# A change to a kernel

A Trainium2 kernel in raw Bass. Each change is traced through the code before it is run; then its result is given, and at the end why.

## The inputs

From the reference program:

~~~python
kernel_name = 'mk_cond_seq_d1_seqx_r2_a3c5b6'
~~~

The reference program's inputs, by name, type and shape:

~~~text
x: float32 [2, 2048, 576]
cond_1152: float32 [2, 576]
L0_cond_w_mod: float32 [576, 3456]
L0_cond_b_mod: float32 [3456]
L0_cond_w_qkv: float32 [576, 1728]
L0_cond_b_qkv: float32 [1728]
L0_cond_g_q: float32 [36]
L0_cond_g_k: float32 [36]
L0_cond_w_proj: float32 [576, 576]
L0_cond_b_proj: float32 [576]
L0_cond_w1: float32 [576, 2304]
L0_cond_b1: float32 [2304]
L0_cond_w2: float32 [2304, 576]
L0_cond_b2: float32 [576]
~~~

## The kernel

This version passes the check below. Parts that the changes do not touch are left out, as marked.

~~~python
import concourse.bass as bass
import numpy as np
from concourse import mybir
from contextlib import ExitStack
F32 = mybir.dt.float32
F32R = mybir.dt.float32r
F16 = mybir.dt.float16
BF16 = mybir.dt.bfloat16
I32 = mybir.dt.int32
ALU = mybir.AluOpType
ACT = mybir.ActivationFunctionType
AX = mybir.AxisListType
B, N, H = 2, 2048, 576
NH = 16
HD = H // NH
MLP = 4 * H
EPS = 1e-6
P = 128
KF = H // P
KT = H - KF * P
KC = KF + 1
CH = 512
TPC = CH // P
NCH = N // CH
NT = N // P
GH = 4
NG = NH // GH
GW = GH * HD
QK = 2 * GH
VW = 2 * HD + 1
VP = VW + 1
RW = HD + 1
RP = RW + 1
SW = 3 * HD + 1
SP = 112
FT = MLP // P
HALF = H // 2
WS = 64.0
STEPS = NT // 2
UNITS = GH * NCH
# ... lines 41 to 46 stand in the diff
    shape[axis] = n
    return v.broadcast_to(shape)
class Cut:
    def __init__(self, w, bias, out, cols, thirds=False):
        self.w, self.bias, self.out, self.cols, self.thirds = w, bias, out, cols, thirds
    def part(self, p0, p1, slot, c0):
        row = self.out[p0:p1, slot, :]
# ... lines 54 to 58 left out
class Cutter:
    PIECE = KC * H
    STAGE = PIECE + 2 * H
    def __init__(self, nc, ctx, tag, stage, mats, w2=None, w2s=None):
        sem = lambda n: ctx.enter_context(nc.semaphore(tag + n))
        self.nc, self.mats, self.w2, self.w2s = nc, mats, w2, w2s
# ... lines 65 to 70 left out
        self.count = len(self.pieces) + len(self.lots)
# ... lines 72 to 81 left out
    def loads(self, n):
# ... lines 83 to 85 left out
    def load(self, sp, n):
        s = n % self.bufs
        if n >= self.bufs:
            sp.wait_ge(self.low, n - self.bufs + 1)
        if n >= len(self.pieces):
            a, m, words, _, _ = self.lot(n)
            sp.dma_start(words.rearrange("p (f n) -> p f n", n=H),
                         self.w2[a * P:(a + m) * P, :].rearrange("(f p) n -> p f n", p=P)).then_inc(self.landed[s], 16)
            return
        m, c0 = self.pieces[n]
        sp.dma_start(self.staged(s)[:, 0:KF, :], m.w[0:KF * P, c0:c0 + H].rearrange("(k p) n -> p k n", p=P)).then_inc(self.landed[s], 16)
        for half in range(2):
            sp.dma_start(self.staged(s)[half * KT:(half + 1) * KT, KF, :], m.w[KF * P:H, c0:c0 + H]).then_inc(self.landed[s], 16)
        if m.bias is not None:
            for row in (64, 96):
                sp.dma_start(self.biases[row:row + 1, s, :], m.bias[c0:c0 + H].unsqueeze(0)).then_inc(self.landed[s], 16)
    def wait_landed(self, eng, n):
        eng.wait_ge(self.landed[n % self.bufs], 16 * sum(self.loads(q) for q in range(n % self.bufs, n + 1, self.bufs)))
    def cut_high(self, act, n):
        self.wait_landed(act, n)
        if n >= len(self.pieces):
            _, _, words, high, _ = self.lot(n)
            act.activation(high, words, ACT.Copy, scale=WS).then_inc(self.high, 1)
            return
        (m, c0), s = self.pieces[n], n % self.bufs
        x = self.staged(s)
        for k in range(KF):
            act.activation(m.part(0, P, k, c0), m.grouped(x[:, k, :]), ACT.Copy, scale=WS)
        act.activation(m.part(0, KT, 8, c0), m.grouped(x[0:KT, KF, :]), ACT.Copy, scale=WS)
        if m.bias is not None:
            act.wait_ge(self.blank, 1)
            act.activation(m.part(0, KT, 9, c0), m.grouped(x[0:KT, KF, :]), ACT.Copy, scale=WS)
            act.activation(m.part(64, 65, 9, c0), m.grouped(self.biases[64:65, s, :]), ACT.Copy, scale=WS)
            act.activation(self.bias_hi[96:97, s, :], self.biases[96:97, s, :], ACT.Copy, scale=WS)
        act.activation(self.tails[KT:P, s, :], x[KT:P, KF, :], ACT.Copy, scale=WS).then_inc(self.high, 1)
# ... lines 121 to 124 left out
    def cut_low(self, dve, n):
        def lower(out, src, hi):
            return self.nc.vector.scalar_tensor_tensor(out=out, in0=src, scalar=WS, in1=hi, op0=ALU.mult, op1=ALU.subtract)
        self.wait_landed(dve, n)
        dve.wait_ge(self.high, n + 1)
        if n >= len(self.pieces):
            _, _, words, high, low = self.lot(n)
            lower(low, words, high).then_inc(self.low, 1)
            return
        (m, c0), s = self.pieces[n], n % self.bufs
        x = self.staged(s)
        for k in range(KF):
            lower(m.part(0, P, KF + k, c0), m.grouped(x[:, k, :]), m.part(0, P, k, c0))
        last = lower(m.part(KT, P, 8, c0), m.grouped(x[KT:P, KF, :]), m.grouped(self.tails[KT:P, s, :]))
        if m.bias is not None:
            last = lower(m.part(96, 97, 9, c0), m.grouped(self.biases[96:97, s, :]), m.grouped(self.bias_hi[96:97, s, :]))
        last.then_inc(self.low, 1)
def modulation(nc, keep, c, w_mod, b_mod, g_q, g_k, b2, gates_dram, w_qkv):
    with ExitStack() as ctx:
        sb = lambda n, s, d: ctx.enter_context(nc.sbuf_tensor(n, s, d))
        sem = lambda n: ctx.enter_context(nc.semaphore(n))
# ... lines 146 to 150 left out
        rows = sb("rows", [B, 4, KC * P], F32)
# ... lines 152 to 159 left out
        cutter = Cutter(nc, ctx, "q_", sb("stage", [P, 3, Cutter.STAGE], F32), [w_qkv])
# ... lines 161 to 164 left out
        ident_zero, gates_ready, gates_stored = sem("ident_zero"), sem("gates_ready"), sem("gates_stored")
# ... lines 166 to 183 left out
        def _(act):
            act.dma_start(brow[:, :, :].rearrange("b v n -> b (v n)"), bcast(b_mod, 0, B)).then_inc(small_loaded, 16)
            act.dma_start(b2row[:, :], bcast(b2, 0, B)).then_inc(small_loaded, 16)
            act.dma_start(gain2[:, 0, :], bcast(g_q, 0, P)).then_inc(small_loaded, 16)
            act.dma_start(gain2[:, 1, :], bcast(g_k, 0, P)).then_inc(small_loaded, 16)
            act.wait_ge(zeroed, 1)
            act.wait_ge(c_loaded, 16 * 2 * B)
            act.activation(eT[:, :, :], cT[:, :, :], ACT.Exp, scale=-1.0).then_inc(exp_ready, 1)
            for n in range(cutter.count):
                cutter.cut_high(act, n)
        @block.gpsimd
# ... lines 195 to 215 stand in the diff
            dve.wait_ge(exp_ready, 1)
            nc.vector.tensor_scalar_add(rT[:, :, :], eT[:, :, :], 1.0).then_inc(silu_step, 1)
            dve.wait_ge(silu_step, 1)
            nc.vector.reciprocal(eT[:, :, :], rT[:, :, :]).then_inc(silu_step, 1)
            dve.wait_ge(silu_step, 2)
            nc.vector.tensor_tensor(sT[:, :, :], cT[:, :, :], eT[:, :, :], ALU.mult).then_inc(silu_ready, 1)
# ... lines 222 to 273 left out
def split_products(xhi, xlo, w, tokens, cols, bias=True):
    for k in range(KF):
        yield xhi[:, k, tokens], w[:, k, cols]
        yield xhi[:, k, tokens], w[:, KF + k, cols]
        yield xlo[:, k, tokens], w[:, k, cols]
    yield xhi[:, KF, tokens], w[:, 8, cols]
    if bias:
# ... lines 281 to 287 stand in the diff
        xf = x.rearrange("b n h -> (b n) h")
        mv = sb("mv", [P, TPC, 2], F32)
# ... lines 290 to 292 left out
        total = sb("total", [P, TPC * QK], F32)
# ... lines 294 to 300 left out
        txc = sb("txc", [P, QK, HD], F32)
        ttotal = sb("ttotal", [P, QK], F32)
# ... lines 303 to 311 stand in the diff
            size = lambda tensors: sum(-(-int(np.prod(shape[1:])) * (2 if d == F16 else 4) // 32) * 32 for _, shape, d in tensors)
            pad = max(map(size, sets)) - size(sets[-1])
# ... lines 314 to 321 left out
        xin, y, aff, stk, raw, xc, p, plo, *_ = overlaid(
# ... lines 323 to 327 left out
            [("p", [P, NP, 2 * CH], F32),
             ("plo", [P, NP, 2 * CH], F32R)])
        sq = raw[:, :, 0:2 * GW]
        ps = ctx.enter_context(nc.psum_tensor("at_ps", [P, 8, 512], F32))
# ... lines 332 to 338 stand in the diff
        xt_ready, aff_ready, xhi_ready, xlo_ready = sem("xt"), sem("aff"), sem("xhi"), sem("xlo")
        qkv_ready, raw_ready = sem("qkv"), sem("raw")
        v_ready, total_ready, xc_ready, sq_ready, ssq_ready, msq_ready, hrstd_ready = (
            sem("v"), sem("total"), sem("xc"), sem("sq"), sem("ssq"), sem("msq"), sem("hrstd"))
# ... lines 343 to 349 stand in the diff
        g_scores, g_max, g_diag, g_row, g_done = sem("g_scores"), sem("g_max"), sem("g_diag"), sem("g_row"), sem("g_done")
        block = ctx.enter_context(nc.Block())
        @block.sync
        def _(sp):
            with sp.Fori(0, B) as b:
                with sp.Fori(0, NCH) as j:
                    J = b * NCH + j
                    sp.wait_ge(y_ready, J + 1)
                    sp.wait_ge(x_loaded, 16 * J + 16)
# ... lines 359 to 368 stand in the diff
                v = v32[:, bass.ds(part * NT, NT), h, :]
                gate = lambda n: pool.tensor_tensor(pgate[:, n:n + 1], keep.eps[:, 0:1], keep.eps[:, 0:1], ALU.add)
                pool.wait_ge(pv_done, done * STEPS + 1)
# ... lines 372 to 374 left out
                pool.wait_ge(vh_ready, it * GH + h + 1)
                gate(1)
                pool.tensor_tensor(v16[:, h % 2, :, RW:VW], v, v16[:, h % 2, :, 0:HD], ALU.subtract).then_inc(head_ready, 1)
            with pool.Fori(0, B) as b:
# ... lines 379 to 384 left out
                for j in range(NCH):
                    C = b * NCH + j
# ... lines 387 to 393 left out
                with pool.Fori(0, NG - 1) as g:
                    it = b * NG + g
                    for h in range(GH):
                        for qc in range(NCH):
                            X = (b * (NG - 1) + g) * NT + h * NCH + qc
# ... lines 399 to 410 left out
        def _(act):
# ... lines 412 to 418 left out
            def tile_high(X):
                act.wait_ge(t_yg, X)
                act.wait_ge(t_tq, X)
                act.copy(tstk[:, :, 1:1 + HD], txc[:, :, :]).then_inc(t_high, 1)
            def tile_high_again():
                act.copy(tstk[:, 0:GH, 1 + 2 * HD:SW], txc[:, 0:GH, :])
                act.copy(tstk[:, GH:QK, 1 + HD:1 + 2 * HD], txc[:, GH:QK, :]).then_inc(t_high, 1)
            def tile_store(X, part, tile):
                act.wait_ge(t_tq, X + 1)
                act.copy(qkT[0:SW, bass.ds(part * QK, QK), bass.ds(tile * P, P)],
# ... lines 429 to 436 stand in the diff
                    if s == LAG and not first:
                        keep_oT(unit)
                    act.wait_ge(scores_ready, n + 1)
                    act.wait_ge(pv_done, n + 1 - NP + 1 if not first or s >= NP else unit * STEPS + 1)
# ... lines 441 to 444 left out
                    X, part = cut
# ... lines 446 to 460 left out
            with act.Fori(0, B) as b:
# ... lines 462 to 473 left out
                for j in range(NCH + 1):
                    C = b * NCH + j
# ... lines 476 to 491 left out
                    if j >= 1:
# ... lines 493 to 495 left out
                        part, heads = stk[:, (j - 1) % 2, :, :, :], xc[:, (j - 1) % 2, :, :, :]
# ... lines 497 to 500 left out
                def group(g, part, cut):
                    it = b * NG + g
                    X = (b * (NG - 1) + g) * NT
# ... lines 504 to 516 left out
        def _(dve):
            def low_parts(unit, u, first=False, cut=None):
                for s in range(STEPS):
                    n, X = unit * STEPS + s, cut
                    if cut is not None and s == 3:
                        dve.wait_ge(t_raw, X + 1)
                        nc.vector.tensor_reduce(ttotal[:, :], traw[:, :, :], AX.X, ALU.add).then_inc(t_total, 1)
                    if cut is not None and s == 7:
                        dve.wait_ge(t_rstd, X + 1)
                        nc.vector.scalar_tensor_tensor(out=txc[:, :, :], in0=txc[:, :, :], scalar=HD ** 0.5, in1=bcast(tssq[:, 1, :], 2, HD),
                                                       op0=ALU.mult, op1=ALU.mult).then_inc(t_yn, 1)
# ... lines 528 to 535 stand in the diff
                        tile_low(X)
                    if s == 3:
                        dve.wait_ge(t_total, X + 1)
                        dve.wait_ge(t_high, 2 * X + 1)
                        nc.vector.scalar_tensor_tensor(out=txc[:, :, :], in0=bcast(ttotal[:, :], 2, HD), scalar=-1.0 / HD, in1=traw[:, :, :],
                                                       op0=ALU.mult, op1=ALU.add).then_inc(t_xc, 1)
                    if s == 5:
                        dve.wait_ge(t_sq, X + 1)
                        nc.vector.tensor_reduce(tssq[:, 0, :], traw[:, :, :], AX.X, ALU.add).then_inc(t_ssq, 1)
                    if s == 7:
                        dve.wait_ge(t_yn, X + 1)
                        nc.vector.tensor_tensor(txc[:, 0:GH, :], txc[:, 0:GH, :], bcast(keep.gain[:, :], 1, GH), ALU.mult).then_inc(t_yg, 1)
            def tile_low(X):
                dve.wait_ge(t_high, 2 * X)
# ... lines 550 to 570 stand in the diff
            with dve.Fori(0, B) as b:
                xt = lambda j, i: xin[:, bass.ds((j % 2) * TPC + i, 1), :].rearrange("p a n -> p (a n)")
                def stats_of(J, j):
                    dve.wait_ge(x_loaded, 16 * (J + 2))
# ... lines 575 to 592 left out
                def low_x(J, j):
                    for k in range(KC):
                        rows = P if k < KF else KT
# ... lines 596 to 614 left out
                for j in range(NCH + 1):
                    C = b * NCH + j
# ... lines 617 to 631 left out
                    if j >= 1:
                        dve.wait_ge(hrstd_ready, C)
                        a = (j - 1) % 2
                        heads = xc[:, a, :, :, :].rearrange("p i e d -> p (i e) d")
# ... lines 636 to 640 left out
                        part = stk[:, a, :, :, :]
# ... lines 642 to 648 left out
                def group(g, part, cut):
                    it = b * NG + g
                    X = (b * (NG - 1) + g) * NT
                    with dve.If(dve_unsafe > 0):
                        with dve.Fori(0, GH * NT) as n:
# ... lines 654 to 657 left out
                            dve.wait_ge(g_max, G + 2)
                            nc.vector.tensor_scalar(diag[:, :], keep.ident16[:, :], nmax[:, 0:1], None, ALU.mult).then_inc(g_diag, 1)
                            dve.wait_ge(g_row, G + 1)
                            nc.vector.tensor_copy(qkT[0:1, bass.ds(part * QK + h, 1), bass.ds(i * P, P)].rearrange("p a n -> p (a n)"),
                                                  ps[0:1, 4, 0:P]).then_inc(g_done, 1)
                        dve.nop()
                    low_parts(it * UNITS, 0, True, X if cut else None)
                    with dve.Fori(1, UNITS) as u:
# ... lines 666 to 672 stand in the diff
        @block.tensor
        def _(pe):
            def scores(unit, part, h, qc, s):
                pe.wait_ge(exp_done, unit * STEPS + s + 1)
# ... lines 677 to 682 left out
            def sums(unit, h, s):
                pe.wait_ge(plo_ready, unit * STEPS + s + 1)
                for a in range(2):
# ... lines 686 to 689 left out
                    last = nc.tensor.matmul(acc[0:RW, bass.ds((unit % 2) * CH, CH)],
                                            vr[:, h % 2, 2 * s + a, 0:RW],
# ... lines 692 to 704 stand in the diff
                    pe.wait_ge(t_evac, X + 1)
                for n in some:
# ... lines 707 to 717 left out
            def transposes(b, j):
                for i in range(TPC):
                    C = b * NCH + j
                    if i == 0:
# ... lines 722 to 728 stand in the diff
                    for e in range(QK):
                        last = nc.tensor.transpose(tq_bank(i)[0:SW, e * P:(e + 1) * P], stk[:, j % 2, i, e, 0:SW], keep.ident16[:, :])
                    last.then_inc(tq_ready, 1)
            pe_unsafe = pe.value_load(keep.unsafe[0:1, 0:1], min_val=0, max_val=1)
            with pe.Fori(0, B) as b:
                def turn(J):
                    pe.wait_ge(y_ready, J + 3)
                    for k in range(KC):
                        pe.wait_ge(aff_ready, J * KC + k + (0 if k else 1))
                        for i in range(TPC):
                            last = nc.tensor.transpose(ps[:, 4 + k % 2, i * P:(i + 1) * P], y[:, i, k * P:(k + 1) * P], keep.ident[:, :])
                        last.then_inc(xt_ready, 1)
                def products(j, tiles):
                    C = b * NCH + j
                    for i in tiles:
                        if j == 0 and i == 0:
                            pe.wait_ge(xlo_ready, (C + 1) * KC + 1)
                            pe.wait_ge(exp_done, b * NG * UNITS * STEPS + 2)
                        elif j > 0 and i % 2 == 0:
                            pe.wait_ge(raw_ready, 2 * C + i // 2 - 1)
                        t0 = (j * TPC + i) * P
                        ops = list(split_products(xhi, xlo, wq, slice(t0, t0 + P), slice(None)))
                        for n, (l, r) in enumerate(ops):
                            last = nc.tensor.matmul(mm_bank(i)[:, 0:3 * GW], l, r[:, 0:3 * GW],
# ... lines 753 to 758 stand in the diff
                turn(b * NCH + NCH - 1)
                products(0, (2, 3))
# ... lines 761 to 767 left out
                def group(g, part, cut):
                    it = b * NG + g
# ... lines 770 to 774 left out
                        pe.wait_ge(t_evac, X0 + 2)
                    with pe.If(pe_unsafe > 0):
# ... lines 777 to 782 stand in the diff
                                                        qkT[0:RW, bass.ds(part * QK + GH + h, 1), c * CH:(c + 1) * CH].rearrange("p a n -> p (a n)"),
                                                        start=True, stop=True)
                            last.then_inc(g_scores, 1)
                            pe.wait_ge(g_diag, G + 1)
                            nc.tensor.matmul(ps[0:1, 4, 0:P], keep.ones16[:, 0:1], diag[:, :], start=True, stop=True).then_inc(g_row, 1)
                        pe.wait_ge(g_done, (it + 1) * GH * NT)
                        pe.nop()
                    def attend(h, qc, first=False):
                        u = h * NCH + qc
                        unit, X = it * UNITS + u, X0 + u
                        if first:
                            keys_ready()
                        for s in range(STEPS):
# ... lines 796 to 807 stand in the diff
                                pe.wait_ge(t_raw, X + 1)
                                tile_transposes(X)
                    for h in range(GH):
                        attend(h, 0, first=(h == 0))
                        with pe.Fori(1, NCH) as qc:
                            attend(h, qc)
                    for s in range(STEPS - LAG, STEPS):
                        sums((it + 1) * UNITS - 1, GH - 1, s)
# ... lines 816 to 835 stand in the diff
        aff = sb("aff", [P, 2, CH], F32)
        ohi = sb("ohi", [P, KC, CH], F16)
        olo = sb("olo", [P, KC, CH], F16)
# ... lines 839 to 844 left out
        w1 = sb("w1", [P, 9, MLP], F16)
        w2s = sb("w2s", [P, 2, FT, H], F16)
        b1col = sb("b1col", [P, FT], F32)
        cutter = Cutter(nc, ctx, "m_", hid[:, :, :, :].rearrange("p a f n -> p a (f n)").bitcast(F32),
                        [Cut(w_proj, b_proj, wp, H), Cut(w1_in, None, w1, MLP)], w2, w2s)
        ps = ctx.enter_context(nc.psum_tensor("ml_ps", [P, 8, 512], F32))
# ... lines 851 to 879 stand in the diff
                             xf[bass.ds(J * CH, CH), :].rearrange("(i p) n -> p i n", p=P)).then_inc(x_loaded, 16)
            def store(J):
# ... lines 882 to 896 stand in the diff
                             x1[:, ((CHUNKS - 1) % 2) * TPC + i, :]).then_inc(stored, 16)
            sp.wait_ge(stored, 16 * (CHUNKS + TPC))
        @block.gpsimd
        def _(pool):
            pool.wait_ge(gates_loaded, 16)
            with pool.Fori(0, CHUNKS) as J:
                pool.wait_ge(mv_ready, J + 1)
                pool.tensor_tensor(rstd[:, 0, :], mv[:, :, 1], keep.eps[:, 0:TPC], ALU.add).then_inc(var_ready, 1)
# ... lines 905 to 907 left out
                for i in range(TPC):
                    row = x1[:, bass.ds((J % 2) * TPC + i, 1), :].rearrange("p a n -> p (a n)")
                    last = pool.tensor_tensor(row, row, gates[:, bass.ds(J // NCH, 1), 2, :].rearrange("p a n -> p (a n)"), ALU.add)
# ... lines 911 to 920 stand in the diff
                    act.wait_ge(xt_ready, n + 1)
# ... lines 922 to 924 left out
                    act.activation(aff[:, k % 2, :], tr_bank(k), ACT.Identity, bias=col(2), scale=col(3)).then_inc(aff_ready, 1)
                    act.wait_ge(aff_ready, n + 1)
                    act.copy(xhi[:, k, :], aff[:, k % 2, :]).then_inc(xhi_ready, 1)
            def gelus(J, f0, f1):
                for f in range(f0, f1):
                    m = J * FT + f
                    act.wait_ge(up_ready, m + 1)
# ... lines 932 to 957 stand in the diff
                gate = gates[:, bass.ds(J // NCH, 1), v, :].rearrange("p a (h n) -> p (a h) n", h=2)
                nc.vector.tensor_tensor(part[:, i % 2, :].rearrange("p (h n) -> p h n", h=2), pair(i), gate, ALU.mult).then_inc(pair_taken, 1)
                dve.wait_ge(pair_taken, r + 1)
                nc.vector.tensor_tensor(row, row, part[:, i % 2, :], ALU.add).then_inc(after, 1)
            def project(J, r0):
                dve.wait_ge(x_loaded, 16 * (J + 1))
# ... lines 964 to 967 left out
                row = lambda i: x1[:, bass.ds((J % 2) * TPC + i, 1), :].rearrange("p a n -> p (a n)")
# ... lines 969 to 983 left out
            def low_x(J, ks=range(KC)):
                for k in ks:
                    rows = P if k < KF else KT
                    dve.wait_ge(xhi_ready, J * KC + k + 1)
                    nc.vector.tensor_tensor(xlo[0:rows, k, :], aff[0:rows, k % 2, :], xhi[0:rows, k, :], ALU.subtract).then_inc(xlo_ready, 1)
            def hidden(J, f0, f1):
                for f in range(f0, f1):
                    m = J * FT + f
                    dve.wait_ge(gelu_done, m + 3)
                    nc.vector.tensor_copy(hhi[:, f, :], g32[:, f % 2, :]).then_inc(hhi_ready, 1)
                    dve.wait_ge(hhi_ready, m + 1)
                    nc.vector.tensor_tensor(hlo[:, f, :], g32[:, f % 2, :], hhi[:, f, :], ALU.subtract).then_inc(hlo_ready, 1)
# ... lines 996 to 1001 left out
            nc.vector.memset(olo[64:P, KF, :], 1.0)
# ... lines 1003 to 1010 stand in the diff
            for n in range(BEFORE_X1, BEFORE_XN):
                cutter.cut_low(dve, n)
            low_x(0)
            for n in range(BEFORE_XN, cutter.count):
                cutter.cut_low(dve, n)
# ... lines 1016 to 1024 stand in the diff
            down(CHUNKS - 1, TPC + 2 * TPC * (CHUNKS - 1))
        @block.tensor
        def _(pe):
            def transposes(src, J, k, ready):
# ... lines 1029 to 1050 stand in the diff
                    pe.wait_ge(pair_taken, r - 1)
                ops = list(ops)
# ... lines 1053 to 1061 left out
            def up(J, f0, f1):
                if f0 == 0:
                    pe.wait_ge(xlo_ready, KC * (J + 1) + 1)
                for f in range(f0, f1):
                    m = J * FT + f
                    piece = ((f + 1) * P - 1) // H
                    if piece > (f * P - 1) // H:
                        pe.wait_ge(cutter.low, piece + 2)
                    pe.wait_ge(gelu_done, m + 1)
                    ops = list(split_products(xhi, xlo, w1, slice(0, CH), slice(f * P, (f + 1) * P), bias=False))
                    for n, (xs, w) in enumerate(ops):
                        last = nc.tensor.matmul(up_bank(f), w, xs, start=(n == 0), stop=(n == len(ops) - 1))
                    last.then_inc(up_ready, 1)
            def down(J, r0, turn=False):
                pe.wait_ge(cutter.low, cutter.count)
                pe.wait_ge(hlo_ready, FT * (J + 1) + 2)
                for i in range(TPC):
                    t = slice(i * P, (i + 1) * P)
                    by_token(i, r0 + i, False, ((l, w) for f in range(FT) for l, w in (
# ... lines 1081 to 1094 stand in the diff
            down(CHUNKS - 1, TPC + 2 * TPC * (CHUNKS - 1))
class Keep:
    def __init__(self, ctx, nc):
# ... lines 1098 to 1104 stand in the diff
        self.gate = sb("gate", [P, 24], F32)
        self.ones16 = sb("ones16", [P, 1], F16)
        self.gain = sb("gain", [P, HD], F32)
# ... lines 1108 to 1120 stand in the diff
    import numpy as _np
    import concourse.bacc as _bacc
# ... lines 1123 to 1130 left out
    o_dram = nc.dram_tensor("attention_out", (B, N, H), F32, kind="Internal").ap()
    gates_dram = nc.dram_tensor("gates_row", (B * 3 * H,), F32, kind="Internal").ap()
    dit_block(nc, *args, out, o_dram, gates_dram)
    return _run(nc, [arrays], core_ids=[0]).results[0]["out_0"]
~~~

## The check

Each version is built for the chip and then run in the instruction-level simulator with its race detector on. The run must end, and the outputs must be finite and agree with the reference within bounds. A version can fail by a data race, a semaphore race, a deadlock, NaN or inf, wrong values, a read of memory that it has not written, or a refusal by the build. The simulator fills memory that was never written with NaN and refuses most reads of bytes that still belong to an earlier tile.

## Change 1, to the kernel above

~~~diff
--- before.py
+++ after.py
@@ -41,6 +41,8 @@
 LAG = 3
 NP = 4
 SAFE = 64.0
+OT = 2
+OS = 3 * 16
 def bcast(ap, axis, n):
     v = ap.unsqueeze(axis)
     shape = list(v.shape)
@@ -195,21 +197,15 @@
         def _(pool):
             pool.memset(keep.ident[:, :], 0.0).then_inc(ident_zero, 1)
             pool.memset(keep.ident16[:, :], 0.0).then_inc(ident_zero, 1)
-            pool.memset(keep.fold[:, :], 0.0).then_inc(ident_zero, 1)
             pool.memset(keep.power[:, :], -0.5)
             pool.memset(keep.eps[:, :], EPS)
             pool.memset(keep.head_eps[:, :], HD * EPS * WS * WS)
             pool.memset(keep.ones16[:, :], 1.0)
-            pool.wait_ge(ident_zero, 3)
+            pool.wait_ge(ident_zero, 2)
             for m in (keep.ident, keep.ident16):
                 last = pool.affine_select(out=m[:, :], in_=m[:, :], compare_op=ALU.not_equal, fill=1.0,
                                           base=0, pattern=[[-1, P]], channel_multiplier=1)
             last.then_inc(ident_done, 1)
-            pool.affine_select(out=keep.fold[:, :], in_=keep.fold[:, :], compare_op=ALU.not_equal, fill=1.0,
-                               base=0, pattern=[[-1, RP]], channel_multiplier=1).then_inc(ident_zero, 1)
-            pool.wait_ge(ident_zero, 4)
-            pool.affine_select(out=keep.fold[:, 0:HD], in_=keep.fold[:, 0:HD], compare_op=ALU.not_equal, fill=1.0,
-                               base=-RW, pattern=[[-1, HD]], channel_multiplier=1)
         @block.vector
         def _(dve):
             nc.vector.memset(cT[KT:P, KF, :], 0.0).then_inc(zeroed, 1)
@@ -281,7 +277,7 @@
         yield xlo[0:97, KF, tokens], w[0:97, 9, cols]
     else:
         yield xlo[0:KT, KF, tokens], w[0:KT, 8, cols]
-def attention(nc, keep, x, o_dram, wq):
+def attention(nc, keep, x, sums_dram, den_dram, wq):
     with ExitStack() as ctx:
         sb = lambda n, s, d: ctx.enter_context(nc.sbuf_tensor("at_" + n, s, d))
         sem = lambda n: ctx.enter_context(nc.semaphore("at_" + n))
@@ -303,9 +299,7 @@
         diag = txc[:, :, :].rearrange("p e d -> p (e d)").bitcast(F16)[:, 0:P]
         tssq = sb("tssq", [P, 2, QK], F32)
         tstk = sb("tstk", [P, QK, SP], F16)
-        oT = sb("oT", [VW, CH], F32)
-        rden = sb("rden", [P, TPC], F32)
-        og = sb("og", [P, NT, HD], F32)
+        oT = sb("oT", [VW, 2, CH], F32)
         pgate = keep.gate[:, 15:19]
         nmax = mv[:, 0, :]
         def overlaid(*sets):
@@ -332,7 +326,6 @@
         mm_bank = lambda i: ps[:, i, :]
         tq_bank = lambda i: ps[:, 4 + i, :].bitcast(F16)
         acc = ps[:, 4:6, :].rearrange("p a n -> p (a n)")
-        fold_bank = ps[:, 6, :]
         tile_bank = ps[:, 7, :]
         x_loaded = sem("x_loaded")
         stats_ready, mv_ready, var_ready, rstd_ready, y_ready = sem("stats"), sem("mv"), sem("var"), sem("rstd"), sem("y")
@@ -343,7 +336,7 @@
         yn_ready, yg_ready, high_ready, low_ready = sem("yn"), sem("yg"), sem("high"), sem("low")
         tq_ready, tq_act, tq_dve, fixed = sem("tq"), sem("tq_act"), sem("tq_dve"), sem("fixed")
         scores_ready, exp_done, plo_ready, pv_done = sem("scores"), sem("exp"), sem("plo"), sem("pv")
-        oT_ready, fold_ready, rden_ready, o_ready, o_stored = sem("oT"), sem("foldr"), sem("rden"), sem("o"), sem("o_stored")
+        oT_ready, oT_stored = sem("oT"), sem("oT_stored")
         t_mm, t_raw, t_total, t_xc, t_sq, t_ssq, t_msq, t_rstd, t_yn, t_yg, t_high, t_low, t_tq, t_evac = (
             sem("t_" + n) for n in ("mm", "raw", "total", "xc", "sq", "ssq", "msq", "rstd", "yn", "yg", "high", "low", "tq", "evac"))
         vh_ready, head_ready = sem("vh"), sem("head")
@@ -359,10 +352,15 @@
                     sp.dma_start(xin[:, bass.ds((j % 2) * TPC, TPC), :],
                                  xf[bass.ds(b * N + j * CH, CH), :].rearrange("(i p) n -> p i n", p=P)).then_inc(x_loaded, 16)
                 with sp.Fori(0, NH) as h:
-                    sp.wait_ge(o_ready, (b * NH + h + 1) * NCH + 1)
-                    sp.dma_start(o_dram[bass.ds(b * N, N), bass.ds(h * HD, HD)].rearrange("(t p) n -> p t n", p=P),
-                                 og[:, :, :]).then_inc(o_stored, 16)
-            sp.wait_ge(o_stored, 16 * (B * NH + 1))
+                    for qc in range(NCH):
+                        C = b * NCH + qc
+                        sp.wait_ge(oT_ready, (b * NH + h) * NCH + qc + 1 + OT)
+                        for part, row in ((0, 0), (1, RW)):
+                            sp.dma_start(sums_dram[part, bass.ds(C, 1), bass.ds(h * HD, HD), :].rearrange("c d t -> (c d) t"),
+                                         oT[row:row + HD, qc % 2, :]).then_inc(oT_stored, 16)
+                        sp.dma_start(den_dram[bass.ds(C, 1), bass.ds(h, 1), :].rearrange("c h t -> (c h) t"),
+                                     oT[HD:RW, qc % 2, :]).then_inc(oT_stored, 16)
+            sp.wait_ge(oT_stored, OS * (B * NG * UNITS + OT))
         @block.gpsimd
         def _(pool):
             def head(it, part, h, done):
@@ -429,8 +427,9 @@
                          tile_bank.bitcast(F16)[0:SW, :].rearrange("p (e n) -> p e n", e=QK)).then_inc(t_evac, 1)
             def keep_oT(done):
                 act.wait_ge(pv_done, done * STEPS + 1)
-                act.wait_ge(fold_ready, done)
-                act.copy(oT[:, :], acc[0:VW, bass.ds(((done + 1) % 2) * CH, CH)]).then_inc(oT_ready, 1)
+                act.wait_ge(oT_stored, done * OS)
+                slot = (done + 1) % 2
+                act.copy(oT[:, bass.ds(slot, 1), :].rearrange("p a n -> p (a n)"), acc[0:VW, bass.ds(slot * CH, CH)]).then_inc(oT_ready, 1)
             def exps(unit, u, first=False, cut=None):
                 for s in range(STEPS):
                     n = unit * STEPS + s
@@ -528,8 +527,6 @@
                     dve.wait_ge(exp_done, n + 3)
                     high = p[:, s % NP, :].bitcast(BF16).rearrange("p (n t) -> p n t", t=2)[:, :, 1]
                     nc.vector.tensor_tensor(plo[:, s % NP, :], p[:, s % NP, :], high, ALU.subtract).then_inc(plo_ready, 1)
-                    if s == LAG + 3 and not first:
-                        finish(unit, u - 1)
                     if cut is None:
                         continue
                     if s == 1 and not first:
@@ -550,21 +547,13 @@
                 for e, at in ((0, 1 + HD), (GH, 1 + 2 * HD)):
                     last = nc.vector.tensor_tensor(tstk[:, e:e + GH, at:at + HD], txc[:, e:e + GH, :], tstk[:, e:e + GH, 1:1 + HD], ALU.subtract)
                 last.then_inc(t_low, 1)
-            def finish(done, u):
-                dve.wait_ge(fold_ready, done + 1)
-                out = fold_bank[:, 0:TPC * RP].rearrange("p (i d) -> p i d", i=TPC)
-                nc.vector.reciprocal(rden[:, :], out[:, :, HD]).then_inc(rden_ready, 1)
-                dve.wait_ge(rden_ready, done)
-                dve.wait_ge(o_stored, 16 * ((done - 1) // NCH + 1))
-                nc.vector.tensor_tensor(og[:, bass.ds((u % NCH) * TPC, TPC), :], out[:, :, 0:HD],
-                                        bcast(rden[:, :], 2, HD), ALU.mult).then_inc(o_ready, 1)
             nc.vector.memset(xlo[64:P, KF, :], 1.0)
             nc.vector.memset(v16[:, :, :, HD:HD + 1], 1.0)
             nc.vector.memset(tstk[:, 0:GH, 0:1], 0.0)
             nc.vector.memset(tstk[:, GH:QK, 0:1], 1.0)
             nc.vector.memset(vr[:, :, :, HD:HD + 1].bitcast(F32), 1.0)
             for n, (s_, credit) in enumerate(((y_ready, 2), (x_loaded, 16), (xlo_ready, 1), (aff_ready, 1), (ssq_ready, 1), (exp_done, 2), (pv_done, 1),
-                               (o_ready, 1), (fold_ready, 1), (o_stored, 16), (g_max, 1),
+                               (oT_ready, OT), (oT_stored, OS * OT), (g_max, 1),
                                                (t_ssq, 1), (t_high, 1), (t_tq, 1), (t_evac, 2))):
                 nc.vector.memset(keep.gate[:, n:n + 1], 0.0).then_inc(s_, credit)
             dve_unsafe = dve.value_load(keep.unsafe[0:1, 0:1], min_val=0, max_val=1)
@@ -666,7 +655,6 @@
                         low_parts(it * UNITS + u, u, False, X + u if cut else None)
                     if cut:
                         tile_low(X + NT)
-                    finish((it + 1) * UNITS, UNITS - 1)
                 with dve.Fori(0, NG - 1) as g:
                     group(g, g % 2, True)
                 group(NG - 1, (NG - 1) % 2, False)
@@ -692,13 +680,6 @@
                                             plo[:, s % NP, a * CH:(a + 1) * CH],
                                             start=False, stop=(s == STEPS - 1 and a == 1), skip_group_check=True)
                 last.then_inc(pv_done, 1)
-            def fold(done):
-                pe.wait_ge(oT_ready, done)
-                pe.wait_ge(o_ready, done)
-                for i in range(TPC):
-                    last = nc.tensor.matmul(fold_bank[:, i * RP:(i + 1) * RP], oT[0:VW, i * P:(i + 1) * P], keep.fold[0:VW, :],
-                                            start=True, stop=True)
-                last.then_inc(fold_ready, 1)
             def tile_products(X, u, g, some):
                 ops = list(split_products(xhi, xlo, wq, bass.ds(u * P, P), slice(None)))
                 if some.start == 0:
@@ -722,7 +703,7 @@
                         pe.wait_ge(low_ready, C + 1)
                         pe.wait_ge(high_ready, 2 * C + 2)
                     if j == 0 and i == 0:
-                        pe.wait_ge(o_ready, b * NG * UNITS + 1)
+                        pe.wait_ge(oT_ready, b * NG * UNITS + OT)
                     elif j > 0 and i == 0:
                         pe.wait_ge(tq_act, 2 * C)
                         pe.wait_ge(tq_dve, 2 * C)
@@ -753,6 +734,7 @@
                                                     start=(n == 0), stop=(n == len(ops) - 1))
                         if i % 2:
                             last.then_inc(qkv_ready, 1)
+                pe.wait_ge(oT_ready, b * NG * UNITS + OT)
                 with pe.Fori(0, NCH - 1) as j:
                     turn(b * NCH + j)
                 products(0, (0, 1))
@@ -777,6 +759,7 @@
                         with pe.Fori(0, GH * NT) as n:
                             G, h, i = it * GH * NT + n, n // NT, n % NT
                             keys_ready()
+                            pe.wait_ge(oT_ready, it * UNITS + OT)
                             pe.wait_ge(g_max, G + 1)
                             for c in range(NCH):
                                 last = nc.tensor.matmul(ps[:, c, :], qkT[0:RW, bass.ds(part * QK + h, 1), bass.ds(i * P, P)].rearrange("p a n -> p (a n)"),
@@ -796,12 +779,12 @@
                             scores(unit, part, h, qc, s)
                             if s == LAG and isinstance(qc, int):
                                 pe.wait_ge(head_ready, it * GH + h + 1)
+                            if s == LAG:
+                                pe.wait_ge(oT_ready, unit - 1 + OT)
                             if s >= LAG:
                                 sums(unit, h, s - LAG)
                             elif not first:
                                 sums(unit - 1, h - 1 if isinstance(qc, int) else h, s - LAG + STEPS)
-                            if s == LAG + 2 and not first:
-                                fold(unit)
                             if cut and s < 2:
                                 tile_products(X, u, g, range(7 * s, 7 * s + 7))
                             if cut and s == 4 and not first:
@@ -816,20 +799,32 @@
                     if cut:
                         pe.wait_ge(t_raw, X0 + NT)
                         tile_transposes(X0 + NT)
-                    fold((it + 1) * UNITS)
                 with pe.Fori(0, NG - 1) as g:
                     group(g, g % 2, True)
                 group(NG - 1, (NG - 1) % 2, False)
-def mlp(nc, keep, x, o_dram, out, w_proj, b_proj, w1_in, b1, w2, gates_dram):
+def head_rows(k):
+    f, end = k * P, min((k + 1) * P, H)
+    while f < end:
+        h, d = f // HD, f % HD
+        heads = (end - f) // HD if d == 0 else 0
+        width = heads * HD if heads else min(HD - d, end - f)
+        yield f - k * P, f - k * P + width, h, max(heads, 1)
+        f += width
+def mlp(nc, keep, x, sums_dram, den_dram, rden_dram, out, w_proj, b_proj, w1_in, b1, w2, gates_dram):
     with ExitStack() as ctx:
         sb = lambda n, s, d: ctx.enter_context(nc.sbuf_tensor("ml_" + n, s, d))
         sem = lambda n: ctx.enter_context(nc.semaphore("ml_" + n))
         xf = x.rearrange("b n h -> (b n) h")
         outf = out.rearrange("b n h -> (b n) h")
         gates = sb("gates", [P, B, 3, H], F32)
-        tok = sb("tok", [P, TPC, KC * P], F32)
+        held = sb("held", [P, 2 * 3 * CH], F32)
+        tok = held[:, 0:TPC * KC * P].rearrange("p (i n) -> p i n", i=TPC)
+        slot = held[:, :].rearrange("p (s v n) -> p s v n", s=2, v=3)
+        total = lambda k: slot[:, k % 2, 0, :]
         x1 = sb("x1", [P, 2 * TPC, H], F32)
         part = sb("part", [P, 2, H], F32)
+        DW = NH * N // P
+        den_half = lambda t, b: t[b * NCH:(b + 1) * NCH, :, :].rearrange("c h t -> (c h t)").rearrange("(p n) -> p n", p=P)
         stats = sb("stats", [P, TPC, 2, 6], F32)
         mv = sb("mv", [P, TPC, 2], F32)
         rstd = sb("rstd", [P, 2, TPC], F32)
@@ -851,29 +846,39 @@
         up_bank = lambda f: ps[:, f % 2, :]
         pair = lambda r: ps[:, 2 + 2 * (r % 2):4 + 2 * (r % 2), 0:HALF]
         tr_bank = lambda k: ps[:, 6 + k % 2, :]
-        o_loaded, x_loaded, stored = sem("o_loaded"), sem("x_loaded"), sem("stored")
-        ot_ready, ohi_ready, olo_ready = sem("ot"), sem("ohi"), sem("olo")
+        held_loaded, x_loaded, stored = [sem("held_loaded0"), sem("held_loaded1")], sem("x_loaded"), sem("stored")
+        den_loaded, rden_ready, rden_stored = sem("den_loaded"), sem("rden"), sem("rden_stored")
+        added, o_ready, ohi_ready, olo_ready = sem("added"), sem("o"), sem("ohi"), sem("olo")
         pair_ready, pair_taken, x1_ready = sem("pair"), sem("pair_taken"), sem("x1r")
         stats_ready, mv_ready, var_ready, rstd_ready, y_ready, x1b_ready = (
             sem("stats"), sem("mv"), sem("var"), sem("rstd"), sem("y"), sem("x1b"))
         xt_ready, aff_ready, xhi_ready, xlo_ready = sem("xt"), sem("aff"), sem("xhi"), sem("xlo")
         up_ready, gelu_done, hhi_ready, hlo_ready, out_ready = sem("up"), sem("gelu"), sem("hhi"), sem("hlo"), sem("outr")
         CHUNKS = B * NCH
-        WITH_UP = ((0, FT // 2, (0, 1)), (FT // 2, FT // 2 + 2, (2, 3)), (FT // 2 + 2, FT // 2 + 4, (4,)), (FT // 2 + 4, FT, ()))
+        ADD_AT, HIGH_AT, LOW_AT = ({f0 + 3 * k: k for k in range(KC)} for f0 in (1, 2, 3))
+        sides = lambda k: (0,) if k < KF else (0, KT)
+        loads = [len(sides(k)) * (2 + len(list(head_rows(k)))) for k in range(KC)]
+        per_chunk = [sum(loads[a::2]) for a in range(2)]
+        so_far = [sum(loads[k % 2:k + 1:2]) for k in range(KC)]
         WITH_DOWN = ((0, 1), (2, 3), (4,), ())
         BEFORE_X1, BEFORE_XN = 3, 5
         gates_loaded, b1_loaded = sem("gates_loaded"), sem("b1_loaded")
         block = ctx.enter_context(nc.Block())
         @block.sync
         def _(sp):
-            def load(J, first=False, weights=False):
-                if not first:
-                    sp.wait_ge(xt_ready, J * KC)
-                o = o_dram[bass.ds(J * CH, CH), :].rearrange("(i p) n -> p i n", p=P)
-                sp.dma_start(tok[:, :, 0:H], o).then_inc(o_loaded, 16)
-                sp.dma_start(tok[:, :, H:KC * P], o[:, :, KF * P:H]).then_inc(o_loaded, 16)
-                if weights:
-                    cutter.load(sp, 0)
+            def load_sums(J, ks):
+                for k in ks:
+                    rows = P if k < KF else KT
+                    if k >= 2:
+                        sp.wait_ge(olo_ready, J * KC + k - 1)
+                    for side in sides(k):
+                        for part in range(2):
+                            sp.dma_start(slot[side:side + rows, k % 2, part, :],
+                                         sums_dram[part, bass.ds(J, 1), k * P:k * P + rows, :].rearrange("c d t -> (c d) t")).then_inc(held_loaded[k % 2], 16)
+                        for p0, p1, h, heads in head_rows(k):
+                            den = rden_dram[bass.ds(J, 1), h:h + heads, :].rearrange("c h t -> (c h) t")
+                            sp.dma_start(slot[side + p0:side + p1, k % 2, 2, :], bcast(den, 1, (p1 - p0) // heads)).then_inc(held_loaded[k % 2], 16)
+            def load_x(J, first=False):
                 if not first:
                     sp.wait_ge(stored, 16 * J)
                 sp.dma_start(x1[:, bass.ds((J % 2) * TPC, TPC), :],
@@ -882,15 +887,34 @@
                 sp.wait_ge(out_ready, TPC * (J + 1))
                 sp.dma_start(outf[bass.ds(J * CH, CH), :].rearrange("(i p) n -> p i n", p=P),
                              x1[:, bass.ds((J % 2) * TPC, TPC), :]).then_inc(stored, 16)
-            load(0, first=True, weights=True)
+            for b in range(B):
+                sp.dma_start(part[:, b, 0:DW], den_half(den_dram, b)).then_inc(den_loaded, 16)
+            cutter.load(sp, 0)
+            load_x(0, first=True)
+            for b in range(B):
+                sp.wait_ge(rden_ready, b + 1)
+                sp.dma_start(den_half(rden_dram, b), part[:, b, DW:2 * DW]).then_inc(rden_stored, 16)
+            sp.wait_ge(rden_stored, 16 * B)
+            load_sums(0, (0, 1))
             sp.dma_start(gates[:, :, :, :].rearrange("p b v n -> p (b v n)"), bcast(gates_dram, 0, P)).then_inc(gates_loaded, 16)
             with nc.allow_non_contiguous_dma(reason="a short vector"):
                 sp.dma_start(b1col[:, :], b1.rearrange("(f p) -> p f", p=P)).then_inc(b1_loaded, 16)
-            for n in range(1, cutter.count):
+            for n in range(1, BEFORE_X1):
                 cutter.load(sp, n)
-            with sp.Fori(0, CHUNKS - 1) as J:
-                load(J + 1)
+            load_sums(0, (2, 3, 4))
+            for n in range(BEFORE_X1, cutter.count):
+                cutter.load(sp, n)
+            sp.wait_ge(xt_ready, KC)
+            load_sums(1, (0, 1))
+            with sp.Fori(0, CHUNKS - 2) as J:
+                load_x(J + 1)
+                load_sums(J + 1, (2, 3, 4))
+                sp.wait_ge(xt_ready, (J + 2) * KC)
+                load_sums(J + 2, (0, 1))
                 store(J)
+            load_x(CHUNKS - 1)
+            load_sums(CHUNKS - 1, (2, 3, 4))
+            store(CHUNKS - 2)
             for i in range(TPC):
                 sp.wait_ge(out_ready, TPC * (CHUNKS - 1) + i + 1)
                 sp.dma_start(outf[(CHUNKS - 1) * CH + i * P:(CHUNKS - 1) * CH + (i + 1) * P, :],
@@ -911,10 +935,9 @@
                 last.then_inc(x1b_ready, 1)
         @block.scalar
         def _(act):
-            def high_o(J, ks=range(KC)):
-                for k in ks:
-                    act.wait_ge(ot_ready, J * KC + k + 1)
-                    act.copy(ohi[:, k, :], tr_bank(k)).then_inc(ohi_ready, 1)
+            def high_o(J, k):
+                act.wait_ge(o_ready, J * KC + k + 1)
+                act.copy(ohi[:, k, :], total(k)).then_inc(ohi_ready, 1)
             def affine(J):
                 for k in range(KC):
                     n = J * KC + k
@@ -932,26 +955,33 @@
                     act.wait_ge(hlo_ready, m + 1)
                     act.activation(g32[:, f % 2, :], up_bank(f), ACT.Gelu_apprx_tanh, bias=b1col[:, f:f + 1],
                                    scale=1.0 / WS).then_inc(gelu_done, 1)
-            high_o(0)
-            for n in range(BEFORE_XN):
+            cutter.cut_high(act, 0)
+            for k in range(KC):
+                high_o(0, k)
+            for n in range(1, BEFORE_XN):
                 cutter.cut_high(act, n)
             affine(0)
             for n in range(BEFORE_XN, cutter.count):
                 cutter.cut_high(act, n)
             act.wait_ge(b1_loaded, 16)
             with act.Fori(0, CHUNKS - 1) as J:
-                for f0, f1, ks in WITH_UP:
-                    gelus(J, f0, f1)
-                    high_o(J + 1, ks)
+                for f in range(FT):
+                    gelus(J, f, f + 1)
+                    if f in HIGH_AT:
+                        high_o(J + 1, HIGH_AT[f])
                 affine(J + 1)
             gelus(CHUNKS - 1, 0, FT)
         @block.vector
         def _(dve):
-            def low_o(J, ks=range(KC)):
-                for k in ks:
-                    rows = P if k < KF else KT
-                    dve.wait_ge(ohi_ready, J * KC + k + 1)
-                    nc.vector.tensor_tensor(olo[0:rows, k, :], tr_bank(k)[0:rows, :], ohi[0:rows, k, :], ALU.subtract).then_inc(olo_ready, 1)
+            def whole_o(J, k):
+                dve.wait_ge(held_loaded[k % 2], 16 * (per_chunk[k % 2] * J + so_far[k]))
+                nc.vector.tensor_tensor(total(k), total(k), slot[:, k % 2, 1, :], ALU.add).then_inc(added, 1)
+                dve.wait_ge(added, J * KC + k + 1)
+                nc.vector.tensor_tensor(total(k), total(k), slot[:, k % 2, 2, :], ALU.mult).then_inc(o_ready, 1)
+            def low_o(J, k):
+                rows = P if k < KF else KT
+                dve.wait_ge(ohi_ready, J * KC + k + 1)
+                nc.vector.tensor_tensor(olo[0:rows, k, :], total(k)[0:rows, :], ohi[0:rows, k, :], ALU.subtract).then_inc(olo_ready, 1)
             def residual(J, i, r, v, after):
                 row = x1[:, bass.ds((J % 2) * TPC + i, 1), :].rearrange("p a n -> p (a n)")
                 dve.wait_ge(pair_ready, r + 1)
@@ -1003,8 +1033,14 @@
             for n, (s_, credit) in enumerate(((stored, 16), (gelu_done, 2), (hlo_ready, 2), (xlo_ready, 1))):
                 nc.vector.memset(keep.gate[:, n:n + 1], 0.0).then_inc(s_, credit)
             cutter.clear()
-            low_o(0)
-            for n in range(BEFORE_X1):
+            for b in range(B):
+                dve.wait_ge(den_loaded, 16 * B)
+                nc.vector.reciprocal(part[:, b, DW:2 * DW], part[:, b, 0:DW]).then_inc(rden_ready, 1)
+            cutter.cut_low(dve, 0)
+            for k in range(KC):
+                whole_o(0, k)
+                low_o(0, k)
+            for n in range(1, BEFORE_X1):
                 cutter.cut_low(dve, n)
             dve.wait_ge(gates_loaded, 16)
             project(0, 0)
@@ -1016,9 +1052,12 @@
             dve.wait_ge(cutter.low, cutter.count)
             nc.vector.memset(keep.gate[:, 22:23], 0.0)
             with dve.Fori(0, CHUNKS - 1) as J:
-                for f0, f1, ks in WITH_UP:
-                    hidden(J, f0, f1)
-                    low_o(J + 1, ks)
+                for f in range(FT):
+                    hidden(J, f, f + 1)
+                    if f in ADD_AT:
+                        whole_o(J + 1, ADD_AT[f])
+                    if f in LOW_AT:
+                        low_o(J + 1, LOW_AT[f])
                 project(J + 1, TPC + 2 * TPC * J)
                 down(J, 2 * TPC + 2 * TPC * J, turn=True)
             hidden(CHUNKS - 1, 0, FT)
@@ -1029,22 +1068,13 @@
                 for i in range(TPC):
                     last = nc.tensor.transpose(tr_bank(k)[:, i * P:(i + 1) * P], src[:, i, k * P:(k + 1) * P], keep.ident[:, :])
                 last.then_inc(ready, 1)
-            def turn_o(J, ks=range(KC), first=False):
-                if ks:
-                    pe.wait_ge(o_loaded, 32 * (J + 1))
-                for k in ks:
-                    if k >= 2:
-                        pe.wait_ge(olo_ready, J * KC + k - 1)
-                    elif not first:
-                        pe.wait_ge(aff_ready, J * KC)
-                    transposes(tok, J, k, ot_ready)
-            def turn_y(J, ks=range(KC)):
+            def turn_y(J, ks=range(KC), first=False):
                 pe.wait_ge(y_ready, J + 1)
                 for k in ks:
                     if k >= 2:
                         pe.wait_ge(aff_ready, J * KC + k - 1)
-                    else:
-                        pe.wait_ge(olo_ready, (J + 1) * KC)
+                    elif not first:
+                        pe.wait_ge(aff_ready, J * KC)
                     transposes(tok, J, k, xt_ready)
             def by_token(i, r, first, ops):
                 if not first or i >= 2:
@@ -1081,14 +1111,11 @@
                         (hhi[:, f, t], w2s[:, 0, f, :]), (hhi[:, f, t], w2s[:, 1, f, :]), (hlo[:, f, t], w2s[:, 0, f, :]))))
                     if turn and WITH_DOWN[i]:
                         turn_y(J + 1, WITH_DOWN[i])
-            turn_o(0, first=True)
             pe.wait_ge(cutter.low, 1)
             project(0, 0, first=True)
-            turn_y(0)
+            turn_y(0, first=True)
             with pe.Fori(0, CHUNKS - 1) as J:
-                for f0, f1, ks in WITH_UP:
-                    up(J, f0, f1)
-                    turn_o(J + 1, ks)
+                up(J, 0, FT)
                 project(J + 1, TPC + 2 * TPC * J)
                 down(J, 2 * TPC + 2 * TPC * J, turn=True)
             up(CHUNKS - 1, 0, FT)
@@ -1098,7 +1125,6 @@
         sb = lambda n, s, d: ctx.enter_context(nc.sbuf_tensor(n, s, d))
         self.ident = sb("ident", [P, P], F32)
         self.ident16 = sb("ident16", [P, P], F16)
-        self.fold = sb("fold", [P, RP], F32)
         self.power = sb("power", [P, TPC * QK], F32)
         self.eps = sb("eps", [P, TPC], F32)
         self.head_eps = sb("head_eps", [P, TPC * QK], F32)
@@ -1108,13 +1134,15 @@
         self.unsafe = sb("unsafe", [P, 1], I32)
         self.cols = sb("cols", [P, B, 4, KC], F32)
 def dit_block(nc, x, c, w_mod, b_mod, w_qkv, b_qkv, g_q, g_k, w_proj, b_proj, w1, b1, w2, b2, out, o_dram, gates_dram):
-    o_flat = o_dram.rearrange("b n h -> (b n) h")
+    sums_dram = nc.dram_tensor("head_sums", (2, B * NCH, H, CH), F32, kind="Internal").ap()
+    den_dram = nc.dram_tensor("head_den", (B * NCH, NH, CH), F32, kind="Internal").ap()
+    rden_dram = nc.dram_tensor("head_rden", (B * NCH, NH, CH), F32, kind="Internal").ap()
     with ExitStack() as ctx:
         keep = Keep(ctx, nc)
         with nc.sbuf_tensor("wq", [P, 10, 3 * H], F16) as wq:
             modulation(nc, keep, c, w_mod, b_mod, g_q, g_k, b2, gates_dram, Cut(w_qkv, b_qkv, wq, 3 * H, thirds=True))
-            attention(nc, keep, x, o_flat, wq)
-        mlp(nc, keep, x, o_flat, out, w_proj, b_proj, w1, b1, w2, gates_dram)
+            attention(nc, keep, x, sums_dram, den_dram, wq)
+        mlp(nc, keep, x, sums_dram, den_dram, rden_dram, out, w_proj, b_proj, w1, b1, w2, gates_dram)
 _INS = ["x", "cond_1152"] + ["L0_cond_" + n for n in
         ("w_mod", "b_mod", "w_qkv", "b_qkv", "g_q", "g_k", "w_proj", "b_proj", "w1", "b1", "w2", "b2")]
 def kernel(**inputs):
~~~

### Trace

1. The hunks in order.
 - Constants `OT = 2` and `OS = 48`.
 - Modulation: `keep.fold` memset and selects go, and `ident_zero` is waited at 2.
 - Attention: `oT` becomes `[VW, 2, CH]`; `rden`, `og`, `fold_bank` (bank 6) and their semaphores go; `oT_stored` comes.
 - Sync: three stores per unit into `sums_dram` and `den_dram`.
 - Scalar: `keep_oT` waits on `oT_stored` and writes one of two slots.
 - Vector: `finish` goes and the credits change.
 - Tensor: `fold` goes and `oT_ready` waits are added.
 - MLP: `held` overlays `tok` and `slot`; softmax denominators are inverted through `part` and `rden_dram`; `whole_o` replaces the `o` transposes; `turn_y` and the load order change.
 - `dit_block`: three DRAM tensors.

2. `ident_zero`: two memsets increment it and the wait is 2. It closes at once. The memset of `keep.fold` and the selects into `fold` were the only other users.

3. `oT` contents. `VW = 2*36+1 = 73` and `RW = 37`. The stores take rows 0:36, 37:73 and 36:37. `copy(oT[:, slot], acc[0:VW, ...])` writes all 73 rows, so every stored byte is written. Unit U uses `acc` half U % 2; `keep_oT(done = U+1)` picks `(done + 1) % 2 = U % 2`; sync reads `qc % 2`, and U % 4 = qc because NCH = 4. The slots agree.

4. Does TensorE overwrite `acc` too early? At `s == LAG` unit U waits `oT_ready >= U-1+2`. The half was last used by unit U-2, copied by `keep_oT(U-1)`, which brings the value to 2+(U-1) = U+1. That equals the wait. For U = 0 the wait is 1 and for U = 1 it is 2; the credit covers both. The turn for b = 1 waits 64+2 before touching banks 4 and 5, which is every unit of b = 0. Closed by `pe.wait_ge(oT_ready, unit - 1 + OT)`.

5. Credit order on `oT_ready`. VectorE credits `pv_done`, then `oT_ready`, then `oT_stored`. ScalarE's first increment sits behind `act.wait_ge(oT_stored, 48)`, which needs the later credit. The credit therefore precedes the first real increment.

6. `oT_stored`, with real numbers. The credit is 96, and each unit adds 3 × 16 = 48.
 - `keep_oT(1)` waits 48 and `keep_oT(2)` waits 96; both pass on credit.
 - `keep_oT(3)` writes slot 0 again and waits 144. It means "the three stores of unit 0 are complete".
 - Sync issues unit 0's stores after `oT_ready >= 3` and unit 1's after `oT_ready >= 4`. Between them there is no wait on `oT_stored`.
 
 So may unit 1's stores be in flight with unit 0's when 144 is tested? `oT_ready = 4` comes from `keep_oT(2)`, which needed only the credit. Nothing forces unit 0's stores to have ended.

7. A middle trip. `keep_oT(U+2)` waits 48(U+2) = 96+48U, meant as stores 0..U-1. Unit U's stores are issued after `keep_oT(U+1)`, whose wait of 96+48(U-1) covers only 0..U-2. Stores of U-1 and U are thus both outstanding on one semaphore. The last 48 counts can be 32 from U-1 and 16 from U. The Trainium skill's DMA page says that two DMAs in flight sharing one semaphore can pass such a wait early, that completion is not FIFO per issuing engine, and that each in-flight slot needs its own semaphore. If the wait passes this way, the copy rewrites a slot that a store may still be reading.

8. Could another wait serialise the stores? `sp.wait_ge(oT_ready, ...)` is the only one in that loop, and the final `OS * (B*NG*UNITS + OT)` is a total. The loads of `xin` differ: `sp.wait_ge(x_loaded, 16 * J + 16)` stands before each issue, so only one load is outstanding. `held_loaded` is split in two by parity. The protection is absent only at `oT_stored`. The finding stands: different increments can meet the wait.

9. DRAM handover. The attention's last line waits 48 × (128+2) = 6240 = 96 + 128 × 48, all stores. The MLP's reads of `den_dram` and `sums_dram` follow that total. `den_half` has 4 × 16 × 512 = 32768 = 128 × 256 elements, and DW = 256.

10. `part` is used for denominators at columns 0:512 of 576. `rden_stored` is waited at 32 before any `load_sums`, and VectorE reaches `residual` only after `whole_o`, which needs those loads. No overlap with the early stores remains. Both `den_loaded` waits are the full 32.

11. `held_loaded`. Even k = 0, 2, 4 share one semaphore, odd k = 1, 3 the other. Load k = 2 waits `olo_ready >= J*5+1`, so k = 0 is wholly consumed first; k = 3 waits 2 and k = 4 waits 3. The next chunk's k = 0, 1 wait for `xt_ready` of the whole chunk, which also frees `tok`. For k = 4 both sides 0 and 64 are loaded, so the full 128-row add reads written rows. Closed.

12. Start-up deadlock? Sync loads piece 0, sums 0 and 1, pieces 1 and 2 (piece 2 waits `low >= 1`), then sums 2 to 4. VectorE runs `cut_low(0)` first, which supplies 1, and ScalarE cuts piece 0 before `high_o`. In the loop ADD is at f = 1, HIGH at 2 and LOW at 3, each after what it needs. No cycle.

13. Operand shapes. `bcast(den, 1, 36)` gives `[3, 36, 512]` against a `[108, 512]` destination. The counts are equal, but the ranks differ. The Trainium skill does not say whether the builder takes this. It stays a small risk of refusal.

14. Space. `held` is 12288 bytes against 10240 for `tok`, and `fold` frees about 160. Some MLP tensors are in left-out lines, so the total cannot be formed. Growth is under 2 KiB.

15. Weighing. The buffer flow, credits and MLP overlay close. The one fault follows from printed lines on every unit from the third on: two slots' stores share `oT_stored`, and an intermediate wait cannot tell them apart. Values may well come out right where stores are short against a unit, so only a race check would expose it. The forecast is a semaphore race at `act.wait_ge(oT_stored, done * OS)`, with the shape question in step 13 a distant second.

Verdict before the run: it fails with a semaphore race (chance of passing: 22 in 100).

### Result

The version failed with a semaphore race.

~~~text
SemaphoreRace: Activation (I-9055) waits for semaphore $160 at_oT_stored >= 144, which can be met by SP (I-402) (incremented it to 112), SP (I-407) (incremented it to 128), SP (I-416) (incremented it to 144) and also by SP (I-428) (incremented it to 160), SP (I-433) (incremented it to 176), SP (I-440) (incremented it to 192): on hardware the wait may pass after either.
~~~

## Trying a fix

Steps 6 and 7 found it: `at_oT_stored >= 144` is `keep_oT(3)`; I-402, I-407 and I-416 are unit 0's stores, I-428, I-433 and I-440 unit 1's. The repair orders each unit's stores after the earlier increments; `slot` in `keep_oT` is a runtime value, so splitting the semaphore needs more.

~~~diff
--- before.py
+++ after.py
@@ -356,4 +356,5 @@
                         C = b * NCH + qc
                         sp.wait_ge(oT_ready, (b * NH + h) * NCH + qc + 1 + OT)
+                        sp.wait_ge(oT_stored, OS * ((b * NH + h) * NCH + qc + OT))
                         for part, row in ((0, 0), (1, RW)):
                             sp.dma_start(sums_dram[part, bass.ds(C, 1), bass.ds(h * HD, HD), :].rearrange("c d t -> (c d) t"),
~~~

Unit U's stores now issue after `oT_stored` reaches 96 + 48U, the very count that `keep_oT(U + 2)` awaits, so their increments follow all counted ones. For unit 0 the credit of 96 suffices. Later waits need only stores already issued, so no cycle arises. The `held_loaded`, `den_loaded` and `rden_stored` waits recount cleanly. What remains is a second fault in the MLP, whose overlay of `tok` and `slot` partly rests on left-out lines. Chance of passing: 80 in 100.

The patched version passed the check.

The run confirms that ordering each unit's stores after the full earlier count clears the race, and no second fault showed in the MLP; the patched version was not run on a chip. The patch cures the fault. It gives up the overlap between one unit's stores and the next unit's, but keeps both `oT` slots, so ScalarE may still fill one while the other is stored.

## Why change 1 failed

The deciding rule is on the Trainium skill's DMA page: two DMAs in flight on one semaphore can satisfy a wait before the earlier has landed. By that page a chip can be harmed too: ScalarE may overwrite a slot that a store still reads.

Before the change VectorE waited on `o_stored` before it rewrote `og`, and the next head's store needed the later `o_ready`. One store at a time was in flight.

The trace in hindsight. Steps 6 and 7 decided it and hold, and step 8 rightly found no other wait in that loop. Recounted and right: `oT_ready` of U+1 in step 4, the total of 6240 in step 9, 32768 elements in the same step, and 12288 against 10240 bytes in step 14. Step 12's "piece 2 waits `low >= 1`" rests on `self.bufs` being 2, which no printed line shows. The same step says that VectorE runs `cut_low(0)` first, but the two reciprocals come before it and wait for `den_loaded`. This closes no cycle, because sync issues both `den_dram` loads before anything else. The failing run already settles the refusal doubt of step 13 and the space doubt of step 14, since the program was built and simulated. That the MLP part passes the check is shown by the patched version, which keeps it unchanged.

To carry over. When transfers for two slots can be in flight on one completion semaphore, look at each wait that counts only some of the increments. Every increment that it does not count must be ordered after the wait, or after the increments that it does count, as the patch does. Where neither order holds, give each slot its own semaphore and apply the same test to each.
